# Stacked graph network layers with weighted edge messages and batch norm

A Trainium2 kernel in raw Bass, and a series of changes to it. Each change is traced through the code, then its result is given.

Each layer walks BLOCKS blocks of up to 32 edge tiles, split into eight quads. GpSimd gathers source rows into the slots of `rows`, the vector engine turns them into messages, and the tensor engine sums them by destination with one-hot matrices; some tiles are gathered by matmuls on `src_onehot` and `table_parts` instead. The scalar engine moves PSUM results to SBUF, and the sums of edge weights are prepared through `w_parts_cur`, `w_ps` and `w_sum`. After the edges come the dense products with batch norm, and the next layer's table is staged in the upper slots of `rows`. Counting semaphores, several of them given one initial increment by the vector engine, order all of this, and a flag chooses between this path and a slow one.

## The inputs

The reference program's inputs, by name, type and shape:

~~~text
x: float32 [1250, 512]
src: int32 [40000]
dst: int32 [40000]
edge_weight1: float32 [40000, 1]
L0_gnn_eps: float32 [4]
L0_gnn_We: float32 [4, 1, 512]
L0_gnn_be: float32 [4, 512]
L0_gnn_W1: float32 [4, 512, 512]
L0_gnn_b1: float32 [4, 512]
L0_gnn_gamma: float32 [4, 512]
L0_gnn_beta: float32 [4, 512]
L0_gnn_W2: float32 [4, 512, 512]
L0_gnn_b2: float32 [4, 512]
~~~

## The kernel

This version passes the check below. Parts that the changes do not touch are left out, as marked.

~~~python
import numpy as np
import concourse.bass as bass
from concourse import mybir
from contextlib import ExitStack
def gnn_layers(nc, x_pad, src_t, src_late, dst_t, w_t, We, be, W1, W2, b2, vectors, eps, out):
    fp32 = mybir.dt.float32
    bf16 = mybir.dt.bfloat16
    fp32r = mybir.dt.float32r
    i32 = mybir.dt.int32
    ALU = mybir.AluOpType
    ACT = mybir.ActivationFunctionType
    P = 128
    L, D, _ = W1.shape
    C = D // P
    N = out.shape[0]
    BLOCKS = x_pad.shape[0] // P
    T_PAD = src_t.shape[1]
    EDGES = 32 * N
    WIN, RUN, MARGIN = 32, 4, 16
    PAIR = 16
    WINDOWS = PAIR // RUN
    STEP = 2 * PAIR
    HALF = P // 2
    T = -(-EDGES // P)
    LAST = T - (BLOCKS - 1) * STEP
    assert T_PAD == BLOCKS * STEP and STEP * P == P * EDGES // N
    QUADS = STEP // 4
    EPS = 1e-05
    TAIL = N - (BLOCKS - 1) * P + MARGIN
    WARM = 4
    GAP = 4
    GUARD = 2 * P
    PLACED = HALF + 2 * MARGIN
    table = nc.dram_tensor("node_table", (N, D), fp32, kind="Internal").ap()
# ... lines 35 to 40 left out
    RUNS = list(range(0, PAIR, RUN))
    FULL = quads_of(0, RUNS, PAIR, [4] * 4) + quads_of(1, RUNS, PAIR, [4] * 4)
    PARTS = 2
    PRODUCTS = [(part, b) for part in range(PARTS) for b in range(BLOCKS)]
    SHORT = LAST - PAIR
    SHORT_RUNS = [-(-SHORT * g // WINDOWS) for g in range(WINDOWS)]
    FINAL = quads_of(0, RUNS, PAIR, [4] * 4) + quads_of(1, SHORT_RUNS, SHORT, [SHORT - 6, 3, 2, 1])
# ... lines 48 to 51 left out
    STEPS = [FULL] * (BLOCKS - 1) + [FINAL]
    def pe_quads(l, i):
        if i == BLOCKS - 1:
            return (1, 4)
        return (4, 7) if l == 0 and i < 4 else (1, 4, 7)
    ON_PE = [[{STEPS[i][q][-1][1] for q in pe_quads(l, i)} for i in range(BLOCKS)] for l in range(L)]
    PE_TILES = [[(i, q) for i in range(BLOCKS) for q in pe_quads(l, i)] for l in range(L)]
    COLUMNS = {place: k for k, place in enumerate(PE_TILES[-1])}
    assert all(place in COLUMNS for tiles in PE_TILES for place in tiles)
    PE_DONE = [sum(len(tiles) for tiles in PE_TILES[:l]) for l in range(L + 1)]
# ... lines 62 to 74 left out
    SHARES = [shares_of(l) for l in range(L)]
    FROM_X = 4
    LANDINGS = [[[16 * sum(tile not in ON_PE[l][i] for _, tile, _ in quad) for quad in STEPS[i]]
                 for i in range(BLOCKS)] for l in range(L)]
    def tiles_of(quads, h):
        tiles = [t for q in quads[4 * h:4 * h + 4] for t in q]
        windows = [[t for t in tiles if t[2] == win] for win in range(WINDOWS)]
        return tiles, [w[0] for w in windows], [w[-1] for w in windows]
    ctx = ExitStack()
    with ctx:
        def sb(name, shape, dt=fp32):
            return ctx.enter_context(nc.sbuf_tensor(name, shape, dt))
        def sem(name):
            return ctx.enter_context(nc.semaphore(name))
# ... lines 89 to 106 left out
        src_all = sb("src_all", [P, T_PAD], i32)
        def early(c, k, n=T_PAD):
            return hT[:, c, GUARD + k:GUARD + k + n]
        dst_all = early(0, C * P).bitcast(i32)
# ... lines 111 to 116 left out
        def onehot_bf(h):
            late = hT[:, h, GUARD - MARGIN + (BLOCKS - 2) * P:GUARD - MARGIN + BLOCKS * P]
            return late.bitcast(bf16).rearrange("p (t n) -> p t n", n=WIN)
# ... lines 120 to 158 left out
        def pb(name, shape):
            return ctx.enter_context(nc.psum_tensor(name, shape, fp32))
# ... lines 161 to 171 left out
        def place0(i, n=PLACED):
            return place[:, i % 3, 0:n]
        def place1(i, a, z):
            return place[:, i % 3, P + a:P + z]
# ... lines 176 to 196 left out
        w_placed = sem("w_placed")
        w_sum_ready = sem("w_sum_ready")
        src_padded_ready = sem("src_padded_ready")
        src_cols_ready = sem("src_cols_ready")
        src_turned = sem("src_turned")
        src_rows_ready = sem("src_rows_ready")
        src_spread = sem("src_spread")
        src_bc_ready = sem("src_bc_ready")
        consts_ready = sem("consts_ready")
        x_reloaded = [sem(f"x_reloaded{k}") for k in range(BLOCKS // 2)]
        src_onehot_ready = sem("src_onehot_ready")
        tile_gathered = sem("tile_gathered")
        hi_ready = sem("hi_ready")
        lo_ready = sem("lo_ready")
        be_added = sem("be_added")
        W2_loaded = sem("W2_loaded")
# ... lines 213 to 217 left out
        params_loaded = sem("params_loaded")
        landed = [sem(f"landed{q}") for q in range(QUADS)]
        v_ready = [sem(f"v_ready{q}") for q in range(QUADS)]
        quad_summed = [sem(f"quad_summed{q}") for q in range(QUADS)]
# ... lines 222 to 260 left out
        def y_stage(b):
            return rows[:, b, :]
        def table_stage(b):
            return rows[:, STEP // 2 + b, :]
        def last_h(c):
            return h_ps[:, 0, :] if c == 0 else y_ps[c - 1][:, 0:P]
        SLOW_SUMS = 8
# ... lines 268 to 272 left out
        WRITES = 16 * sum(len(real_rows(b)) for b in range(BLOCKS))
        PARAMS = 16 * 5
        def landed_count(q, l, i):
            return (sum(step[q] for layer in LANDINGS[:l] for step in layer)
                    + sum(step[q] for step in LANDINGS[l][:i + 1]))
        spread_banks = [y_ps[0], y_ps[1], pair_ps[0]]
        SPREADS = -(-len(COLUMNS) // C)
        ORDER = [BLOCKS - 1] + list(range(BLOCKS - 1))
        MORE_WRITES = WRITES + 16 * len(real_rows(ORDER[-1]))
        HALVES = [slice(0, D // 2), slice(D // 2, D)]
        def y_half(h):
            return y_ps[(BLOCKS - 1 + h) % 3][:, HALVES[h]]
        FEW = 2
        GROUPS = [slice(0, FEW), slice(FEW, C)]
        LAG = 4
        AHEAD = 3
        HR_ORDER = [(m, c) for g in GROUPS for m in range(AHEAD) for c in range(C)[g]]
        HR_ORDER += [(m, c) for m in range(AHEAD, BLOCKS) for c in range(C)]
        def hi_part(k):
            b = ORDER[k]
            nc.scalar.copy(table_parts[:, 0, b, :], table_stage(b)).then_inc(hi_ready, 1)
        def lo_part(engine, ops, k, n, ready):
            b = ORDER[k]
            engine.wait_ge(hi_ready, n + k + 1)
            ops.tensor_tensor(table_parts[:, 1, b, :], table_stage(b), table_parts[:, 0, b, :],
                              ALU.subtract).then_inc(ready, 1)
        x_order = [BLOCKS // 2 - 1] + list(range(BLOCKS // 2 - 1))
        block = ctx.enter_context(nc.Block())
# ... lines 301 to 310 left out
            def write_block(b, part=slice(0, D)):
                for a, z, n in real_rows(b):
                    sp.dma_start(table[n:n + z - a, part], rows[a:z, STEP // 2 + b, part]).then_inc(table_written, 16)
# ... lines 314 to 346 left out
        def _(pool):
# ... lines 348 to 356 left out
            def gather_quad(q, l, i, source, places):
                for slot, tile, _ in STEPS[i][q]:
                    if tile in ON_PE[l][i]:
                        continue
                    t = STEP * i + tile
                    nc.gpsimd.indirect_dma_start(
                        rows[:, slot, :], None, source,
                        bass.IndirectOffsetOnAxis(places[:, t:t + 1], 0)).then_inc(landed[q], 16)
            pool.wait_ge(src_loaded, 16)
            pool.wait_ge(src_padded_ready, 1)
            for q in range(FROM_X):
                gather_quad(q, 0, 0, x_pad[:, :], src_padded)
            pool.wait_ge(flag_ready, 1)
            slow = pool.value_load(flag[0:1, 0:1], min_val=0, max_val=1)
            def layer_begins(l):
                pool.wait_ge(table_written, MORE_WRITES * l + WRITES)
                pool.wait_ge(x_updated, BLOCKS * l + 1)
            with pool.If(slow == 0):
                for l in range(L):
                    layer_begins(l)
                    for i in range(BLOCKS):
                        for q in range(FROM_X if l == 0 and i == 0 else 0, QUADS):
                            if i == 0 and q == QUADS // 2:
                                pool.wait_ge(lo_ready, BLOCKS * (l + 1))
                            pool.wait_ge(quad_summed[q], BLOCKS * l + i + 1)
                            gather_quad(q, l, i, table[:, :], src_all)
            with pool.Else():
                for q in range(FROM_X):
                    pool.wait_ge(landed[q], landed_count(q, 0, 0))
                for l in range(L):
                    layer_begins(l)
                    with pool.Fori(0, T) as t:
                        pool.wait_ge(slow_cols, T * l + t + 1)
                        pool.sem_inc(slow_waited, 1)
                        nc.gpsimd.indirect_dma_start(
                            rows[:, 0, :], None, table[:, :],
                            bass.IndirectOffsetOnAxis(src_one[:, 0:1], 0)).then_inc(slow_landed, 16)
                    pool.nop()
        @block.scalar
        def _(act):
            def move_parts(step, h):
                nc.scalar.copy(w_parts_cur[:, h * PAIR:(h + 1) * PAIR, :],
                               w_parts[:, STEP * step + h * PAIR:STEP * step + (h + 1) * PAIR, :]).then_inc(w_cols_ready[h], 1)
            def keep_consts():
                nc.scalar.copy(cols_ps, cols[:, 0:P])
                nc.scalar.copy(node_ps, node[:, :]).then_inc(consts_ready, 1)
# ... lines 403 to 410 left out
            def keep_spread(m):
                act.wait_ge(src_spread, m + 1)
                k, z = C * m, min(C * m + C, len(COLUMNS))
                nc.scalar.copy(src_bc[:, k:z, :].rearrange("q b p -> q (b p)"),
                               spread_banks[m % 3][:, 0:(z - k) * P]).then_inc(src_bc_ready, 1)
            def copy_w(b):
                act.wait_ge(w_summed[0], b + 2)
# ... lines 418 to 425 left out
            for m in range(3):
                keep_spread(m)
            act.wait_ge(w_parts_ready, 1)
            move_parts(0, 0)
            move_parts(0, 1)
            for k in range(BLOCKS):
                act.wait_ge(staged, k + 1)
                hi_part(k)
                if k == 1:
                    copy_w(0)
                elif k + 2 < SPREADS:
                    keep_spread(k + 2 + (k == 0))
            for loaded in x_loaded:
                act.wait_ge(loaded, 16)
            def scale_u(n, i):
                act.wait_ge(block_summed, n + 1)
                nc.scalar.activation(u[:, :], x_now[:, i, :], ACT.Identity, scale=eps1[:, 0:1]).then_inc(u_scaled, 1)
# ... lines 443 to 447 left out
            def copy_pair(h, n, summed, value):
                act.wait_ge(block_summed, n + 1)
                act.wait_ge(summed, value)
                nc.scalar.copy(pair_sb[:, h, :], pair_ps[h][:, :]).then_inc(pair_copied[h], 1)
            def finish_block(n):
                act.wait_ge(block_summed, n + 2)
                act.wait_ge(h_summed, n + 1)
                nc.scalar.copy(uT[:, :, :], uT_ps[:, :, :]).then_inc(uT_copied, 1)
# ... lines 456 to 471 left out
            def layer_begins(l):
                act.wait_ge(params_loaded, PARAMS * (l + 1))
                nc.scalar.activation(eps1[:, :], eps_cur[:, :], ACT.Identity, bias=1.0).then_inc(eps_ready, 1)
                act.wait_ge(eps_ready, l + 1)
            def edges(l):
                for i in range(BLOCKS):
                    n = BLOCKS * l + i
                    if 0 < i:
                        copy_pair(1, n - 1, quad_summed[7], n + 1)
                    if l == 0:
                        if 0 < i:
                            next_w(i)
                        if i < BLOCKS - 1:
                            move_parts(i + 1, 0)
                            move_parts(i + 1, 1)
                    if 0 < i:
                        finish_block(n - 1)
                        nc.scalar.copy(carry[:, :], pair_sb[:, 1, :]).then_inc(carry_copied, 1)
                    scale_u(n, i)
                    copy_pair(0, n, quad_summed[3], n + 2)
                    if 0 < i:
                        finish_h(n - 1, i - 1)
                copy_pair(1, n, quad_summed[7], n + 2)
                finish_block(n)
                act.wait_ge(h_copied, n + 1)
                nc.scalar.activation(unread[:, :], eps_col[:, :], ACT.Sqrt)
            def slow_edges(l):
                act.wait_ge(src_loaded, 16)
                act.wait_ge(negw_ready, 1)
                with act.Fori(0, T) as t:
                    act.wait_ge(slow_done, T * l + t + 1)
                    nc.scalar.copy(src_one[:, :], src_all[:, bass.ds(t, 1)])
                    nc.scalar.copy(row_one[:, :], row_all[:, bass.ds(t, 1)])
                    nc.scalar.copy(negw_one[:, :], negw_all[:, bass.ds(t, 1)]).then_inc(slow_cols, 1)
                with act.Fori(0, BLOCKS) as i:
                    n = BLOCKS * l + i
# ... lines 508 to 510 left out
            def dense(l):
                def std_of(g):
                    f = GROUPS[g]
                    act.wait_ge(var_ready, C * l + f.stop)
                    nc.scalar.activation(std[:, f], mv[:, f, 1], ACT.Sqrt, bias=eps_col[:, 0:1]).then_inc(std_ready, 1)
# ... lines 516 to 519 left out
                def bn_relus(m):
                    for k, (place, c) in enumerate(HR_ORDER):
                        if place == m or m == 0 and place < AHEAD:
                            if k == 0:
                                std_of(0)
# ... lines 525 to 530 left out
                def prepare_layer():
                    act.wait_ge(We_loaded, 16 * (l + 2))
                    nc.scalar.copy(We_ps[:, :], We_bc[:, :]).then_inc(We_ready, 1)
# ... lines 534 to 546 left out
                else:
# ... lines 548 to 564 left out
                    act.wait_ge(x_updated, BLOCKS * (l + 1) + 1)
                act.sem_inc(params_free, 1)
            with act.If(slow == 0):
                for l in range(L):
# ... lines 569 to 577 left out
        def _(dve):
            done = [0]
            def then_wait(ins):
                done[0] += 1
                ins.then_inc(prep, 1)
                dve.wait_ge(prep, done[0])
# ... lines 584 to 586 left out
            nc.vector.memset(w_sum[:, :], 0.0)
            nc.vector.memset(w_parts[:, T_PAD:, :], 0.0)
            for s in w_summed + quad_summed + pair_copied + [carry_copied, block_summed, uT_copied, h_summed,
                                                             h_copied, slow_done, x_updated]:
                dve.sem_inc(s, 1)
            dve.wait_ge(src_loaded, 16)
            nc.vector.tensor_scalar(src_padded[:, :], src_all[:, 0:PAIR], float(MARGIN), None,
                                    ALU.add).then_inc(src_padded_ready, 1)
            dve.wait_ge(dst_loaded, 16)
            then_wait(nc.vector.tensor_scalar(row_all[:, :], dst_all[:, :], float(MARGIN), None, ALU.add))
            dve.sem_inc(row_ready, 1)
            dve.wait_ge(iotas, 1)
            then_wait(nc.vector.tensor_tensor(rest[:, :], row_all[:, :], starts[:, :], ALU.subtract))
            then_wait(nc.vector.tensor_scalar(local_all[:, :], rest[:, :], 0.0, None, ALU.is_lt))
            then_wait(nc.vector.scalar_tensor_tensor(rest[:, :], rest[:, :], float(PLACED - 1), local_all[:, :],
                                                     ALU.is_gt, ALU.add))
            dve.wait_ge(base_spread, 1)
            whole = T - SHORT
            def window_begins(a, z, run):
                first = base_ps[:, a:z].rearrange("p (r k) -> p r k", k=run)[:, :, 0:1]
                return first.to_broadcast([P, (z - a) // run, run])
            def local_of(a, z, run):
                return nc.vector.tensor_tensor(
                    local_all[:, a:z].rearrange("p (r k) -> p r k", k=run),
                    row_all[:, a:z].rearrange("p (r k) -> p r k", k=run), window_begins(a, z, run), ALU.subtract)
            local_of(0, whole, RUN)
            for g, (a, z) in enumerate(zip(SHORT_RUNS, SHORT_RUNS[1:] + [T_PAD - whole])):
                last = local_of(whole + a, whole + z, z - a)
            then_wait(last)
            then_wait(nc.vector.scalar_tensor_tensor(rest[:, :], local_all[:, :], 0.0, rest[:, :], ALU.is_lt, ALU.add))
            nc.vector.scalar_tensor_tensor(rest[:, :], local_all[:, :], float(WIN - 1), rest[:, :],
                                           ALU.is_gt, ALU.add, accum_out=bad[:, :]).then_inc(bad_counted, 1)
            def make_onehot(to, at, tiles):
                return nc.vector.tensor_tensor(
                    to, cols_ps[:, 0:WIN].unsqueeze(1).to_broadcast([P, tiles, WIN]),
                    local_all[:, at:at + tiles].unsqueeze(2).to_broadcast([P, tiles, WIN]), ALU.is_equal)
            def make_src_onehot(l, k):
                at = COLUMNS[PE_TILES[l][k]]
                nc.vector.tensor_tensor(
                    src_onehot[:, k % 2, :, :], node_ps.unsqueeze(2).to_broadcast([P, BLOCKS, P]),
                    src_bc[:, at:at + 1, :].to_broadcast([P, BLOCKS, P]),
                    ALU.is_equal).then_inc(src_onehot_ready, 1)
            def make_place(i):
                nc.vector.tensor_scalar(place0(i, P), cols_ps, target[:, 2 * i:2 * i + 1], None, ALU.is_equal)
                nc.vector.tensor_scalar(place1(i, 0, PLACED), cols_ps[:, 0:PLACED], target[:, 2 * i + 1:2 * i + 2], None,
                                        ALU.is_equal).then_inc(place_ready, 1)
# ... lines 633 to 640 left out
            dve.wait_ge(bad_summed, 1)
            then_wait(nc.vector.tensor_scalar(ok[:, :], pair_ps[1][:, 0:1], 0.0, None, ALU.is_equal))
            nc.vector.tensor_scalar(flag[:, :], ok[0:1, 0:1], 0.0, None, ALU.is_equal).then_inc(flag_ready, 1)
            nc.vector.tensor_scalar(mask_lo[:, :], node[:, :], 0.0, None, ALU.is_ge)
            windows = [slice(WIN * g, WIN * (g + 1)) for g in range(WINDOWS)]
            for g, at in enumerate(windows):
                last = nc.vector.tensor_scalar(place_in[at, :], part[at, :], float(-WIN * g), None, ALU.add)
            then_wait(last)
            nc.vector.scalar_tensor_tensor(mask[:, :], node[:, :], float(N), mask_lo[:, :], ALU.is_lt, ALU.mult)
            for g, at in enumerate(windows):
# ... lines 651 to 653 left out
                last = nc.vector.tensor_scalar(target[at, 2 * BLOCKS - 1:2 * BLOCKS], base_ps[at, first:first + 1],
                                               place_in[at, 0:1], None, ALU.add)
            then_wait(last)
            then_wait(nc.vector.tensor_tensor(target[:, :], target[:, :], starts[:, 0:T_PAD:PAIR], ALU.subtract))
            dve.wait_ge(w_loaded, 16)
            then_wait(nc.vector.tensor_scalar(negw_all[:, :], w_all[:, :], -1.0, None, ALU.mult))
            dve.sem_inc(negw_ready, 1)
            left = negw_all
            for k in range(3):
                then_wait(nc.vector.tensor_copy(w_parts[:, 0:T_PAD, k], left[:, :]))
                if k < 2:
                    then_wait(nc.vector.tensor_tensor(rest[:, :], left[:, :], w_parts[:, 0:T_PAD, k], ALU.subtract))
                    left = rest
            dve.sem_inc(w_parts_ready, 1)
            def w_onehots(b):
                for h in range(2):
                    dve.wait_ge(w_summed[h], b + 1)
                    make_onehot(onehot_bf(h), STEP * b + h * PAIR, PAIR).then_inc(w_onehot_ready[h], 1)
            def keep_w(b):
                dve.wait_ge(w_placed, b + 1)
                return nc.vector.tensor_reduce(w_sum[:, b:b + 1], w_sum_ps, mybir.AxisListType.X, ALU.add)
            dve.wait_ge(consts_ready, 1)
            w_onehots(0)
            make_place(0)
            dve.wait_ge(be_loaded, 16)
            for k, b in enumerate(ORDER):
                dve.wait_ge(x_loaded[b // 2], 16)
                nc.vector.tensor_tensor(table_stage(b), x_now[:, b, :], be_bc[:, :], ALU.add).then_inc(staged, 1)
                if k:
                    lo_part(dve, nc.vector, k - 1, 0, lo_ready)
            lo_part(dve, nc.vector, BLOCKS - 1, 0, lo_ready)
            then_wait(keep_w(0))
            nc.vector.tensor_scalar(w_sum[:, 0:1], w_sum[:, 0:1], ok[:, 0:1], None, ALU.mult).then_inc(w_sum_ready, 1)
            dve.wait_ge(staged, BLOCKS)
            dve.wait_ge(We_ready, 1)
            dve.sem_inc(params_free, 3)
            def messages(q, l, i):
                dve.wait_ge(landed[q], landed_count(q, l, i))
                if l == 0 and i == 0 and q < FROM_X:
                    for slot, tile, _ in STEPS[i][q]:
                        if tile not in ON_PE[l][i]:
                            last = nc.vector.tensor_tensor(rows[:, slot, :], be_ps, rows[:, slot, :], ALU.add)
                    last.then_inc(be_added, 1)
                    dve.wait_ge(be_added, q + 1)
                for slot, tile, _ in STEPS[i][q]:
                    t = STEP * i + tile
                    We_of, row = We_ps[:, :], rows[:, slot, :]
                    if tile in ON_PE[l][i]:
                        k = PE_TILES[l].index((i, q))
                        dve.wait_ge(tile_gathered, PE_DONE[l] + k + 1)
                        We_of, row = We_bc[:, :], y_ps[k % 2][:, :]
                    last = nc.vector.scalar_tensor_tensor(rows[:, slot, :], We_of, negw_all[:, t:t + 1], row,
                                                          ALU.mult, ALU.max)
                last.then_inc(v_ready[q], 1)
            def finish_u(n, weight, ready):
                dve.wait_ge(u_scaled, n + 1)
                return nc.vector.scalar_tensor_tensor(u[:, :], We_ps[:, :], weight, u[:, :],
                                                      ALU.mult, ALU.add).then_inc(ready, 1)
# ... lines 712 to 717 left out
            def late_stats(slot, a, z):
                for c in range(C):
                    last = nc.vector.bn_stats(stats[:, c, slot, :], hT[:, c, a:z])
                return last
            def mean_and_variance(l, c):
                dve.wait_ge(stats_done, C * l + c + 1)
                nc.vector.bn_aggr(mv[:, c, :], stats[:, c, 2:BLOCKS + 2, :].rearrange("p s k -> p (s k)"),
                                  ).then_inc(var_ready, 1)
            def bn_scales(l, g):
# ... lines 727 to 734 left out
                dve.wait_ge(bn_chain, 3 * (2 * l + g) + 3)
                nc.vector.tensor_tensor(bn_bias[:, f], vec[:, 2, f], bn_shift[:, f], ALU.subtract).then_inc(bn_ready, 1)
            def kept_stats(i):
                for c in range(C):
                    last = nc.vector.bn_stats(stats[:, c, i, :], hT[:, c, P * i:P * (i + 1)])
                return last
            def edge_step(l, i):
                n = BLOCKS * l + i
                for h in range(2):
                    dve.wait_ge(quad_summed[4 * h + 3], n + 1)
                    tiles = SHORT if i == BLOCKS - 1 and h == 1 else PAIR
                    make_onehot(onehot[:, h, 0:tiles, :], STEP * i + h * PAIR, tiles).then_inc(onehot_ready, 1)
                    for q in range(4 * h, 4 * h + 4):
                        messages(q, l, i)
                        if q in pe_quads(l, i):
                            k = PE_TILES[l].index((i, q)) + 2
                            if k < len(PE_TILES[l]):
                                make_src_onehot(l, k)
                        if q == 3 and l == 0 and 0 < i:
                            keep_w(i).then_inc(w_sum_ready, 1)
                            dve.wait_ge(w_sum_ready, i + 1)
                        if q == 4 and i > 2:
                            dve.wait_ge(h_copied, n)
                            kept_stats(i - 1)
                        if q == 5 and i < BLOCKS - 1 and l == 0:
                            w_onehots(i + 1)
                        if q == (6 if i < BLOCKS - 1 else 4):
                            finish_u(n, w_sum[:, i:i + 1], u_ready)
                        if q == 6 and i < BLOCKS - 1:
                            dve.wait_ge(block_summed, n + 1)
                            make_place(i + 1)
                        if q == 6 and i == BLOCKS - 1:
                            dve.wait_ge(h_copied, n + 1)
                            kept_stats(i)
                            late_stats(BLOCKS, GUARD + (BLOCKS - 2) * P, GUARD - MARGIN + (BLOCKS - 1) * P)
            dve.wait_ge(src_bc_ready, SPREADS)
            dve.wait_ge(cleared, 1)
            dve.wait_ge(flag_ready, 1)
            dve.wait_ge(w_sum_ready, 1)
            slow = dve.value_load(flag[0:1, 0:1], min_val=0, max_val=1)
            def layer_begins(l):
                dve.wait_ge(x_updated, BLOCKS * l + 1)
                dve.wait_ge(We_ready, l + 1)
                dve.wait_ge(consts_ready, l + 1)
            def edges(l):
                if l:
                    make_place(0)
                make_src_onehot(l, 0)
                make_src_onehot(l, 1)
                for i in range(BLOCKS):
                    edge_step(l, i)
                for c in range(C):
                    if c < C - 1:
                        dve.wait_ge(h_part_summed, (C - 1) * l + c + 1)
                    else:
                        dve.wait_ge(h_summed, BLOCKS * l + BLOCKS + 1)
                    nc.vector.tensor_scalar(
                        hT[:, c, GUARD - MARGIN + (BLOCKS - 1) * P:GUARD - MARGIN + BLOCKS * P], last_h(c),
                        vec[:, 0, c:c + 1], None, ALU.add).then_inc(h_part_copied if c < C - 1 else h_copied, 1)
                    if c < C - 1:
                        dve.wait_ge(h_part_copied, (C - 1) * l + c + 1)
                    else:
                        dve.wait_ge(h_copied, BLOCKS * l + BLOCKS + 1)
                    if c == FEW:
                        bn_scales(l, 0)
                    nc.vector.bn_stats(stats[:, c, BLOCKS + 1, :],
                                       hT[:, c, GUARD - MARGIN + (BLOCKS - 1) * P:GUARD + N]).then_inc(stats_done, 1)
                    mean_and_variance(l, c)
                bn_scales(l, 1)
            def slow_edges(l):
                sums = rows[:, SLOW_SUMS:SLOW_SUMS + BLOCKS, :]
                dve.sem_inc(quad_summed[7], BLOCKS)
                dve.wait_ge(lo_ready, BLOCKS * (l + 1))
                for q in range(FROM_X):
                    dve.wait_ge(landed[q], landed_count(q, 0, 0))
                if l == 0:
                    make_src_onehot(l, 0)
                dve.wait_ge(table_written, MORE_WRITES * l + WRITES)
                nc.vector.memset(sums, 0.0).then_inc(slow_cleared, 1)
                dve.wait_ge(slow_cleared, l + 1)
                with dve.Fori(0, T) as t:
                    k0 = (2 + BLOCKS) * (T * l + t)
                    dve.wait_ge(slow_landed, 16 * (T * l + t + 1))
                    nc.vector.scalar_tensor_tensor(rows[:, 0, :], We_ps[:, :], negw_one[:, 0:1], rows[:, 0, :],
                                                   ALU.mult, ALU.max).then_inc(slow_chain, 1)
                    dve.wait_ge(slow_chain, k0 + 1)
                    nc.vector.scalar_tensor_tensor(rows[:, 1, :], We_ps[:, :], negw_one[:, 0:1], rows[:, 0, :],
                                                   ALU.mult, ALU.subtract).then_inc(slow_chain, 1)
                    for b in range(BLOCKS):
                        m = BLOCKS * (T * l + t) + b
                        dve.wait_ge(slow_chain, k0 + 2 + b)
                        nc.vector.tensor_scalar(onehot_block, cols[:, 0:P], float(P * b), row_one[:, 0:1],
                                                ALU.add, ALU.is_equal).then_inc(slow_onehot, 1)
                        dve.wait_ge(slow_summed, m + 1)
                        nc.vector.tensor_tensor(sums[:, b, :], sums[:, b, :], y_ps[0][:, :],
                                                ALU.subtract).then_inc(slow_chain, 1)
                    dve.wait_ge(slow_chain, k0 + 2 + BLOCKS)
                    dve.sem_inc(slow_done, 1)
                with dve.Fori(0, BLOCKS) as i:
                    n = BLOCKS * l + i
# ... lines 835 to 842 left out
                late_stats(BLOCKS + 1, GUARD - MARGIN + (BLOCKS - 1) * P, GUARD + N).then_inc(stats_done, C)
                dve.sem_inc(h_part_copied, C - 1)
                for c in range(C):
                    mean_and_variance(l, c)
                bn_scales(l, 0)
                bn_scales(l, 1)
            def dense(l):
# ... lines 850 to 860 left out
                if l == L - 1:
                    def ln_second(k, b):
# ... lines 863 to 865 left out
                        nc.vector.tensor_scalar(y_stage(b), table_stage(b), ln_mv[:, b, 0:1], ln_rstd[:, b:b + 1],
                                                ALU.subtract, ALU.mult).then_inc(ln_ready, 1)
                    for k, b in enumerate(ORDER):
                        if k < BLOCKS - 1:
# ... lines 870 to 883 left out
                else:
                    for k, b in enumerate(ORDER):
# ... lines 886 to 895 left out
                        if k:
                            lo_part(dve, nc.vector, k - 1, BLOCKS * (l + 1), lo_ready)
                    lo_part(dve, nc.vector, BLOCKS - 1, BLOCKS * (l + 1), lo_ready)
                    dve.wait_ge(staged, BLOCKS * (l + 2))
                dve.sem_inc(params_free, 1)
            with dve.If(slow == 0):
                for l in range(L):
# ... lines 903 to 911 left out
        def _(pe):
# ... lines 913 to 920 left out
            def spread_src(m):
                if m >= 3:
                    pe.wait_ge(src_bc_ready, m - 2)
                for k in range(C * m, min(C * m + C, len(COLUMNS))):
                    last = nc.tensor.matmul(spread_banks[m % 3][:, k % C * P:(k % C + 1) * P],
# ... lines 926 to 928 left out
            for m in range(4):
                spread_src(m)
            def sum_w(b):
                if b:
                    pe.wait_ge(w_sum_ready, b)
                    pe.wait_ge(w_copied, 2 * b)
                    pe.wait_ge(h_copied, b)
                for h in range(2):
                    pe.wait_ge(w_onehot_ready[h], b + 1)
                    pe.wait_ge(w_cols_ready[h], b + 1)
                    tiles, firsts, lasts = tiles_of(STEPS[b], h)
                    for t in tiles:
                        _, tile, win = t
                        j = tile - h * PAIR
                        last = nc.tensor.matmul(w_ps[WIN * win:WIN * (win + 1), 3 * h:3 * h + 3],
                                                onehot_bf(h)[:, j, :], w_parts_cur[:, tile, :],
                                                start=t in firsts, stop=t in lasts)
                    last.then_inc(w_summed[h], 1)
            def place_w(b):
                pe.wait_ge(w_copied, 2 * b + 2)
                pe.wait_ge(place_ready, b + 1)
                nc.tensor.matmul(w_sum_ps, place0(b, P), pair_w[:, 0, :], start=True, stop=False, skip_group_check=True)
                if b:
                    nc.tensor.matmul(w_sum_ps[0:PLACED - HALF, :], place1(b - 1, HALF, PLACED), pair_w[:, 2, :],
                                     start=False, stop=False, skip_group_check=True)
                nc.tensor.matmul(w_sum_ps[HALF:P, :], place1(b, 0, HALF), pair_w[:, 1, :],
                                 start=False, stop=True, skip_group_check=True).then_inc(w_placed, 1)
            sum_w(0)
            place_w(0)
            for m in range(4, SPREADS):
                spread_src(m)
            def sum_quad(q, l, i):
# ... lines 961 to 966 left out
                                            onehot[:, h, tile - h * PAIR, :], rows[:, slot, :],
                                            start=t in firsts, stop=t in lasts)
                last.then_inc(quad_summed[q], 1)
            def edge_step(l, i):
                n = BLOCKS * l + i
                final = i == BLOCKS - 1
                for q in range(QUADS):
                    if q % 4 == 0:
                        pe.wait_ge(pair_copied[q // 4], n + 1)
                        pe.wait_ge(onehot_ready, 2 * n + q // 4 + 1)
                    sum_quad(q, l, i)
                    if 0 < i:
                        if q == 0:
                            open_block(n - 1, l, i - 1, True)
                            add_first_pair(n - 1, i - 1)
                        if q == 1 and l == 0:
                            place_w(i)
                        if q == (1 if final else 2):
                            close_block(n - 1, i - 1)
                        if q == 3:
                            product_h(n - 1, l, i - 1)
                    gather_share(l, QUADS * i + q)
                    if q == 5 and final:
                        open_block(n, l, i, True)
                        add_first_pair(n, i)
                    if q == 6 and not final and l == 0:
                        sum_w(i + 1)
            def gather_share(l, place):
                k, products = SHARES[l].get(place, (0, []))
                if not products:
                    return
                if products[0] == PRODUCTS[0]:
                    pe.wait_ge(src_onehot_ready, PE_DONE[l] + k + 1)
                    if k == 0:
                        pe.wait_ge(lo_ready, BLOCKS * (l + 1))
                for part, b in products:
                    last = nc.tensor.matmul(y_ps[k % 2][:, :], src_onehot[:, k % 2, b, :], table_parts[:, part, b, :],
                                            start=(part, b) == PRODUCTS[0], stop=(part, b) == PRODUCTS[-1])
                if products[-1] == PRODUCTS[-1]:
                    last.then_inc(tile_gathered, 1)
            def open_block(n, l, i, pairs):
                pe.wait_ge(u_ready, n + 1)
                pe.wait_ge(uT_copied, n + 1)
                chunks = [slice(c * P, (c + 1) * P) for c in range(C)]
                for c, f in enumerate(chunks):
                    last = nc.tensor.matmul(uT_ps[:, c, :], u[:, f], ident[:, :], start=(c == 0),
                                            stop=not pairs, skip_group_check=True)
                if not pairs:
                    last.then_inc(block_summed, 1)
                    return
                pe.wait_ge(place_ready, n + 1)
                if not i:
                    return
                pe.wait_ge(carry_copied, (BLOCKS - 1) * l + i + 1)
                for c, f in enumerate(chunks):
                    nc.tensor.matmul(uT_ps[:, c, 0:PLACED - HALF], carry[:, f], place1(i - 1, HALF, PLACED),
                                     start=False, stop=False, skip_group_check=True)
            def add_first_pair(n, i):
                pe.wait_ge(pair_copied[0], n + 2)
                for c in range(C):
                    f = slice(c * P, (c + 1) * P)
                    nc.tensor.matmul(uT_ps[:, c, 0:PLACED], pair_sb[:, 0, f], place0(i),
                                     start=False, stop=False, skip_group_check=True)
            def close_block(n, i):
                pe.wait_ge(pair_copied[1], n + 2)
                for c in range(C):
                    last = nc.tensor.matmul(uT_ps[:, c, HALF:P], pair_sb[:, 1, c * P:(c + 1) * P], place1(i, 0, HALF),
                                            start=False, stop=True, skip_group_check=True)
                last.then_inc(block_summed, 1)
            def product_h(n, l, i=None, apart=False):
                pe.wait_ge(params_loaded, PARAMS * (l + 1))
                pe.wait_ge(uT_copied, n + 2)
                pe.wait_ge(h_copied, n + 1)
                if i is not None:
                    pe.wait_ge(w_sum_ready, min(i + 2, BLOCKS))
                for c in range(C):
                    for k in range(C):
                        last = nc.tensor.matmul(last_h(c) if apart else h_ps[:, c, :],
                                                W1_sb[:, k, c * P:(c + 1) * P], uT[:, k, :],
                                                start=(k == 0), stop=(k == C - 1))
                    if c == C - 1:
                        last.then_inc(h_summed, 1)
                    elif apart:
                        last.then_inc(h_part_summed, 1)
            def idle_products(to, times):
                for _ in range(times):
                    nc.tensor.matmul(to, src_onehot[:, 0, 0, :], table_parts[:, 0, 0, :], start=True, stop=True)
            pe.wait_ge(flag_ready, 1)
            slow = pe.value_load(flag[0:1, 0:1], min_val=0, max_val=1)
            def edges(l):
                gather_share(l, -1)
                for i in range(BLOCKS):
                    edge_step(l, i)
                idle_products(y_ps[0][:, :], GAP)
                close_block(BLOCKS * l + i, i)
                idle_products(y_ps[0][:, :], GAP)
                product_h(BLOCKS * l + i, l, i, apart=True)
            def slow_edges(l):
                with pe.Fori(0, T) as t:
                    for b in range(BLOCKS):
                        pe.wait_ge(slow_onehot, BLOCKS * (T * l + t) + b + 1)
                        nc.tensor.matmul(y_ps[0][:, :], onehot_block, rows[:, 1, :],
                                         start=True, stop=True).then_inc(slow_summed, 1)
                with pe.Fori(0, BLOCKS) as i:
                    open_block(BLOCKS * l + i, l, i, False)
                    product_h(BLOCKS * l + i, l)
            def dense(l):
                idle_products(uT_ps[:, :, :].rearrange("p c n -> p (c n)"), WARM)
                pe.wait_ge(W2_loaded, 16 * (l + 1))
                for k, (m, c) in enumerate(HR_ORDER[:-C]):
                    if m < 3 and c == 0:
                        if m + 1 < C - 1:
                            pe.wait_ge(h_part_copied, (C - 1) * l + m + 2)
# ... lines 1080 to 1083 left out
                    elif c == 0:
                        pe.wait_ge(hr_ready, C * (BLOCKS * l + m + 1))
                    if m >= 3 and c == 0:
                        pe.wait_ge(y_added, BLOCKS * l + m - 2)
                    at = GUARD - MARGIN + P * ORDER[m]
# ... lines 1089 to 1100 left out
                pe.wait_ge(y_summed, BLOCKS * (l + 1))
                pe.sem_inc(params_free, 1)
            with pe.If(slow == 0):
                for l in range(L):
# ... lines 1105 to 1110 left out
def kernel(**inputs):
    import concourse.bacc as bacc
    from concourse.bass_utils import run_bass_kernel_spmd
    P, STEP, MARGIN = 128, 32, 16
    x = np.asarray(inputs["x"])
    N, D = x.shape
# ... lines 1117 to 1119 left out
    def padded(a, size, fill, before=0):
        out = np.full((size,) + a.shape[1:], fill, a.dtype)
        out[before:before + a.shape[0]] = a
        return out
    def by_tile(a, fill):
        return np.ascontiguousarray(padded(a, edges, fill).reshape(-1, P).T)
    We, be, W1, b1, gamma, beta, W2, b2, eps = (
        np.asarray(inputs["L0_gnn_" + k]) for k in ("We", "be", "W1", "b1", "gamma", "beta", "W2", "b2", "eps"))
    L = W1.shape[0]
# ... lines 1129 to 1143 left out
    args = [nc.dram_tensor(name, a.shape, mybir.dt.from_np(a.dtype), kind="ExternalInput").ap()
            for name, a in arrays.items()]
    out = nc.dram_tensor("out", (N, D), mybir.dt.float32, kind="ExternalOutput").ap()
# ... lines 1147 to 1150 left out
~~~

## The check

Each version is built for the chip and then run in the instruction-level simulator with its race detector on. The run must end, and the outputs must be finite and agree with the reference within bounds. A version can fail by a data race (a PSUM bank conflict among them), a semaphore race, a deadlock, NaN or inf, wrong values, a read of memory that it has not written, or a refusal by the build. The simulator fills memory that was never written with NaN and refuses most reads of bytes that still belong to an earlier tile.

## Change 1, to the kernel above

~~~diff
--- before.py
+++ after.py
@@ -979,13 +979,15 @@
                         if q == 0:
                             open_block(n - 1, l, i - 1, True)
                             add_first_pair(n - 1, i - 1)
-                        if q == 1 and l == 0:
-                            place_w(i)
                         if q == (1 if final else 2):
                             close_block(n - 1, i - 1)
                         if q == 3:
                             product_h(n - 1, l, i - 1)
                     gather_share(l, QUADS * i + q)
+                    if q == 0 and l == 0 and i == 0:
+                        sum_w(0)
+                    if q == 1 and l == 0:
+                        place_w(i)
                     if q == 5 and final:
                         open_block(n, l, i, True)
                         add_first_pair(n, i)
@@ -1054,6 +1056,8 @@
             pe.wait_ge(flag_ready, 1)
             slow = pe.value_load(flag[0:1, 0:1], min_val=0, max_val=1)
             def edges(l):
+                if l == 0:
+                    pe.wait_ge(src_bc_ready, SPREADS)
                 gather_share(l, -1)
                 for i in range(BLOCKS):
                     edge_step(l, i)
~~~

The change moves the tensor engine's place_w(i) after gather_share and extends it to the first block, adds a sum_w(0) call there, and makes edges wait on src_bc_ready; the earlier sum_w(0) and place_w(0) calls stay. Two things are to be checked: whether w_parts_cur and onehot_bf stay unmodified while the added sum_w(0) reads them, and whether each w_summed and w_placed wait counts the intended block.

`move_parts(step, h)` on the scalar engine writes `w_parts_cur` and increments `w_cols_ready[h]`. Step 0 is moved in the preamble; step 1 is moved at i = 0 of `edges(0)` by `move_parts(i + 1, 0)`, which has no wait of its own. The preamble's `sum_w(0)` was protected because `copy_w(0)` waits for `w_summed[0]` at 2 earlier on the scalar queue. The added `sum_w(0)` runs after quad 0 of block 0. With b = 0 it skips the `if b:` waits, and `pe.wait_ge(w_cols_ready[h], b + 1)` asks for 1, which step 0 already gave. The added `src_bc_ready` wait covers only preamble copies. The added call's matmuls for h = 0 therefore read `w_parts_cur[:, 0:PAIR, :]`, one tile each, with no order against the step 1 write. `w_onehots(1)` asks for `w_summed[h]` at 2, also already reached.

The counts slip too. `w_summed[0]` goes 1, 2, then 3 by the added call, so `copy_w(1)` is released before `sum_w(1)`; `w_placed` reaches 2 on block 0, releasing `keep_w(1)`. Those consumers belong to block 1, so the unordered read in block 0 comes first.

Verdict: it fails with a data race.

Result: the version failed with a data race.

~~~text
RaceCondition: Single-core race (core 0)
READ(w_parts_cur) without proper synchronization with prior op WRITE(w_parts_cur) which is Activation instruction #29, but this READ is only synchronized with Activation instructions through #27.
Prior Instruction I-4136 : ACT TensorCopy wait:S[eps_ready]>=1 out=[dt.bfloat16@w_parts_cur_set:[[96, 128], [1, 48]]] in=[dt.bfloat16@w_parts_set+96:[[1056, 128], [1, 48]]]  update:S[w_cols_ready0]++1
Current Instruction I-10363 :  PE Matmult wait:S[w_cols_ready0]>=1 out=[dt.float32@h_ps_set:[[512, 32], [1, 3]]] in=[dt.bfloat16@w_parts_cur_set:[[96, 128], [1, 3]], dt.bfloat16@hT_set+2528:[[12160, 128], [1, 32]]] start_tensor_calc=True stop_tensor_calc=False tile_size=(128, 32) tile_position=(0, 0) 
~~~

## Change 2, to the kernel above

~~~diff
--- before.py
+++ after.py
@@ -763,14 +763,12 @@
                         if q == 6 and i < BLOCKS - 1:
                             dve.wait_ge(block_summed, n + 1)
                             make_place(i + 1)
-                        if q == 6 and i == BLOCKS - 1:
+                        if q == 7 and i == BLOCKS - 1:
                             dve.wait_ge(h_copied, n + 1)
                             kept_stats(i)
                             late_stats(BLOCKS, GUARD + (BLOCKS - 2) * P, GUARD - MARGIN + (BLOCKS - 1) * P)
-            dve.wait_ge(src_bc_ready, SPREADS)
             dve.wait_ge(cleared, 1)
             dve.wait_ge(flag_ready, 1)
-            dve.wait_ge(w_sum_ready, 1)
             slow = dve.value_load(flag[0:1, 0:1], min_val=0, max_val=1)
             def layer_begins(l):
                 dve.wait_ge(x_updated, BLOCKS * l + 1)
~~~

The change moves the last block's kept_stats and late_stats from q == 6 to q == 7 and drops the vector engine's waits on src_bc_ready and w_sum_ready before the layers. Two things are to be checked: whether every src_bc column is ordered before the make_src_onehot that reads it, and whether w_sum[:, 0:1] is complete before finish_u takes it as its weight.

On the scalar engine `keep_spread` runs for m = 0, 1, 2, then inside the staging loop: m = 3 at k = 0, and m = k + 2 from k = 2, ending at k = SPREADS - 3. Blocks have at most 3 columns, each call takes C, and `GROUPS` with FEW = 2 needs C of at least 3, so SPREADS is at most BLOCKS and `hi_part(BLOCKS - 1)` follows the last call. The preamble's final `lo_part` waits for `hi_ready` at BLOCKS. The Trainium skill's PSUM page makes the scalar queue strict FIFO, so every column is written before `make_src_onehot`.

`w_sum[:, 0:1]` is written by `keep_w(0)` and the multiply by `ok`, both on the vector engine. `finish_u` reads it there at q == 6. In between, `messages` for q = 0 to 3 waits four times on `be_added`, incremented by later instructions of the same FIFO queue, so the scalar is complete.

The moved statistics keep their `h_copied` wait and still precede `stats_done` and `bn_aggr`. Their `hT` columns end where the later `tensor_scalar` begins writing.

Verdict: it passes the check.

Result: the version passed the check.

## Change 3, on top of change 2

~~~diff
--- before.py
+++ after.py
@@ -687,6 +687,17 @@
             dve.wait_ge(staged, BLOCKS)
             dve.wait_ge(We_ready, 1)
             dve.sem_inc(params_free, 3)
+            def first_parts():
+                for k in range(BLOCKS):
+                    lo_part(dve, nc.vector, k, 0, lo_ready)
+            def split_w():
+                left = negw_all
+                for k in range(3):
+                    then_wait(nc.vector.tensor_copy(w_parts[:, 0:T_PAD, k], left[:, :]))
+                    if k < 2:
+                        then_wait(nc.vector.tensor_tensor(rest[:, :], left[:, :], w_parts[:, 0:T_PAD, k], ALU.subtract))
+                        left = rest
+                dve.sem_inc(w_parts_ready, 1)
             def messages(q, l, i):
                 dve.wait_ge(landed[q], landed_count(q, l, i))
                 if l == 0 and i == 0 and q < FROM_X:
@@ -750,7 +761,17 @@
                             k = PE_TILES[l].index((i, q)) + 2
                             if k < len(PE_TILES[l]):
                                 make_src_onehot(l, k)
-                        if q == 3 and l == 0 and 0 < i:
+                        if q == 0 and l == 0 and i == 0:
+                            first_parts()
+                            split_w()
+                            w_onehots(0)
+                            make_place(0)
+                        if q == 1 and l == 0 and i == 0:
+                            dve.wait_ge(src_bc_ready, SPREADS)
+                            make_src_onehot(l, 0)
+                        if q == 2 and l == 0 and i == 0:
+                            make_src_onehot(l, 1)
+                        if q == 3 and l == 0:
                             keep_w(i).then_inc(w_sum_ready, 1)
                             dve.wait_ge(w_sum_ready, i + 1)
                         if q == 4 and i > 2:
@@ -767,8 +788,10 @@
                             dve.wait_ge(h_copied, n + 1)
                             kept_stats(i)
                             late_stats(BLOCKS, GUARD + (BLOCKS - 2) * P, GUARD - MARGIN + (BLOCKS - 1) * P)
+            dve.wait_ge(src_bc_ready, SPREADS)
             dve.wait_ge(cleared, 1)
             dve.wait_ge(flag_ready, 1)
+            dve.wait_ge(w_sum_ready, 1)
             slow = dve.value_load(flag[0:1, 0:1], min_val=0, max_val=1)
             def layer_begins(l):
                 dve.wait_ge(x_updated, BLOCKS * l + 1)
~~~

The change restores two waits, adds first_parts, split_w, w_onehots(0), make_place(0) and two make_src_onehot calls to the first edge_step, and runs keep_w(0) there, keeping the earlier calls. Two things are to be checked: whether waits on w_sum_ready, w_onehot_ready and place_ready count the intended productions, and whether table_stage still holds its staged rows when first_parts reads them.

In the version it starts from, the preamble leaves `w_sum_ready`, `w_onehot_ready[h]` and `place_ready` at 1 for block 0. The added calls raise each to 2, still for block 0. `sum_w(1)` asks for `w_onehot_ready[h]` at `b + 1` = 2, and `dve.wait_ge(w_sum_ready, i + 1)` at i = 1 also asks for 2, so these waits run one production early. That is a second fault: `first_parts()` stands ahead of the added productions in the q == 0 branch.

`table_stage(b)` is `rows[:, STEP // 2 + b, :]`. GpSimd reuses the upper slots for quads 4 to 7 once `pool.wait_ge(lo_ready, BLOCKS * (l + 1))` passes. The preamble's BLOCKS `lo_part` calls satisfy that at layer 0, and `quad_summed[q]` at 1 comes from the initial `sem_inc`. `first_parts` then reads `table_stage(ORDER[0])` after waiting only for `hi_ready` at 1, long met. The vector engine has waited on `landed[0]`; `landed[4]` to `landed[7]` are awaited only in later `messages` calls. Gathers into the staged slots thus overlap this read unordered, and the low parts can be formed from gathered rows.

Verdict: it fails with a data race.

Result: the version failed with a data race.

~~~text
RaceCondition: Single-core race (core 0)
READ(rows) without proper synchronization with prior op WRITE(rows) that updates landed6 to 32, but this READ only waited on landed6 >= 0. The prior op is SDMA packets on SWDGE queue 0 (qPoolDynamic) engines 0,1,2,3,4,5,6,7,8,9,10,11,12,13,14,15 (#24 on engine 0).
Prior Instruction I-320 :  PL DMACopy out=[dt.float32@rows_set+12800:[[16384, 128], [1, 512]]] in=[dt.float32@node_table_set:[[512, 1250], [1, 512]], dt.int32@src_all_set+22:[[320, 128], [1, 1]], R[Pool_last_index_318]] queue=qPoolDynamic mode=Copy oob_is_err=True cce_op=AluOpType.bypass single_packet=False ant_dge_precooked=False  update:S[landed6]+=16
[cut]
~~~
